# A change to a kernel

A Trainium2 kernel in raw Bass. Each change is traced through the code before it is run; then its result is given, and at the end why.

## The inputs

The reference program's inputs, by name, type and shape:

~~~text
x: float32 [8, 128, 256]
ctx_2048: float32 [8, 128, 256]
L0_xattn_Wi: float32 [768, 16]
L0_xattn_bi: float32 [16]
L0_xattn_Wf: float32 [768, 16]
L0_xattn_bf: float32 [16]
L0_xattn_ln_scale: float32 [256]
L0_ffn_gate_w: float32 [8, 256]
L0_ffn_expert_fc1: float32 [8, 176, 256]
L0_ffn_expert_fc2: float32 [8, 176, 256]
L0_ffn_expert_proj: float32 [8, 256, 176]
L0_ffn_shared_fc1: float32 [704, 256]
L0_ffn_shared_fc2: float32 [704, 256]
L0_ffn_shared_proj: float32 [256, 704]
L0_ffn_shared_gate_w: float32 [1, 256]
~~~

## The kernel

This version passes the check below. Parts that the changes do not touch are left out, as marked.

~~~python
from contextlib import ExitStack
import concourse.bass as bass
from concourse import mybir
# ... lines 4 to 9 stand in the diff
DH = E // NH
NEX, FM, FS = 8, 176, 704
GB = 2
NG = B // GB
TOK = GB * S
NPAIR = NH // 2
NC_SH = -(-FS // P)
NC_EX = NEX * FM // P
SLOTS = NC_SH + NC_EX
REST = FS - (NC_SH - 1) * P
UH = 8
UNITS = GB * NH // UH
UW = UH * S
QSCALE = 2.0 ** 11
# ... lines 24 to 29 stand in the diff
def rows(c):
    return REST if c == NC_SH - 1 else P
def t_order():
    order = []
    for it in range(NG + 1):
# ... lines 35 to 49 left out
    for it in range(NG + 1):
# ... lines 51 to 63 left out
N_SLOT = [10, 14]
X2_SLOT = [12, 16]
R_SLOT = 1
def build(nc, x, ctx_in, wg, bias_g, ln_scale, gate_w, up, down, ident, ident16, select, lower, out):
    T_AT, M_AT = t_order(), m_order()
    with ExitStack() as stack:
        def sb(name, shape, dt=F32):
            return stack.enter_context(nc.sbuf_tensor(name, shape, dt))
        def sem(name):
            return stack.enter_context(nc.semaphore(name))
        def bank(name, shape=(P, 512), dt=F32):
            return stack.enter_context(nc.psum_tensor(name, list(shape), dt))
        x_sb = sb("x_sb", [P, B, E])
        ctx_sb = sb("ctx_sb", [P, B, E])
        id32 = sb("id32", [P, P])
        id16 = sb("id16", [P, P], F16)
        sel = sb("sel", [2 * NEX, NC_EX * P], F16)
        low = sb("low", [P, NEX, NEX])
# ... lines 82 to 106 stand in the diff
        gT = sb("gT", [GB * NH, 2, S])
        gabs = sb("gabs", [GB * NH, 3, S])
        lf = sb("lf", [GB * NH, 2, S])
        aM = sb("aM", [GB * NH, 2, S])
# ... lines 111 to 114 left out
        Z = sb("Z", [P, 3, UH, S])
        Chi = sb("Chi", [P, 2, UH, S], F16)
        Clo = sb("Clo", [P, 2, UH, S], F16)
# ... lines 118 to 143 stand in the diff
        pQK = [bank("pQK0"), bank("pQK1")]
        pPV = bank("pPV")
        pU = [bank("pU0"), bank("pU1")]
        pD = bank("pD")
        in_rows = [sem(f"in_rows{b}") for b in range(B)]
# ... lines 149 to 156 stand in the diff
        act_step = sem("act_step")
        pool_step = sem("pool_step")
        pool_const = sem("pool_const")
        wg_part = sem("wg_part")
        mean_var = sem("mean_var")
# ... lines 162 to 166 left out
        v_one = sem("v_one")
        v_res = sem("v_res")
        v_two = sem("v_two")
        q_ready = sem("q_ready")
        k_ready = sem("k_ready")
        v_ready = sem("v_ready")
        T_full, T_free = sem("T_full"), sem("T_free")
        M_full, M_free = sem("M_full"), sem("M_free")
        qT_ok, kT_ok = sem("qT_ok"), sem("kT_ok")
# ... lines 176 to 182 left out
        qk_ok = sem("qk_ok")
# ... lines 184 to 186 left out
        pv_ok = sem("pv_ok")
        pv_used = sem("pv_used")
        x2_ok = sem("x2_ok")
        x2T_ok = sem("x2T_ok")
        lg_ok = sem("lg_ok")
# ... lines 192 to 194 left out
        cT_ok = sem("cT_ok")
        up_ok = sem("up_ok")
# ... lines 197 to 223 stand in the diff
                    sp.wait_ge(z_ok, UNITS * g)
                sp.dma_start(Grow[0:1, :], Gm[:, g % 2, :]).then_inc(g_row_in[g % 2], 16)
            for b in range(B):
                sp.wait_ge(o_ok, b + 1)
                sp.dma_start(out[b], o_sb[:, b, :]).then_inc(stored, 16)
            sp.wait_ge(stored, 16 * B)
        @block.gpsimd
        def _(pool):
            steps = [0]
            def link(instruction):
                steps[0] += 1
                instruction.then_inc(pool_step, 1)
                pool.wait_ge(pool_step, steps[0])
# ... lines 237 to 242 left out
            def norm_rows(n, count, scale):
                pool.wait_ge(mean_var, count)
                link(pool.tensor_scalar(ve[:, n, 0:1], mv[:, n, 1:2], LN_EPS, scale ** -2, ALU.add, ALU.mult))
                pool.tensor_tensor(rstd[:, n, 0:1], ve[:, n, 0:1], half[:, 0:1], ALU.pow).then_inc(rstd_ok, 1)
            def norm_heads(b, count):
                pool.wait_ge(mean_var, count)
# ... lines 249 to 258 stand in the diff
                    n = UNITS * g + u
                    z = Z[:, n % 3]
# ... lines 261 to 264 left out
                                                  Grow[0:1, u * UW:(u + 1) * UW], P))
                    link(pool.affine_select(out=z, in_=z, compare_op=ALU.is_ge, fill=FAR, base=0,
# ... lines 267 to 275 stand in the diff
            def link(instruction):
                steps[0] += 1
                instruction.then_inc(act_step, 1)
                act.wait_ge(act_step, steps[0])
            act.dma_start(id32[:, :], ident).then_inc(in_const, 16)
            act.dma_start(id16[:, :], ident16).then_inc(in_const, 16)
            act.dma_start(wg_in[:, :, :], wg).then_inc(in_wg, 16)
            act.dma_start(bias_sb[:, :], bias_g.partition_broadcast(P)).then_inc(in_wg, 16)
            act.dma_start(lnsc[:, :], ln_scale.partition_broadcast(P)).then_inc(in_late, 16)
            act.dma_start(gw[:, :, :], gate_w).then_inc(in_late, 16)
            act.dma_start(sel[:, :], select).then_inc(in_late, 16)
            act.dma_start(low[:, :, :], lower).then_inc(in_late, 16)
            def operands(b):
                r = b % 2
                act.wait_ge(q_scaled, b + 1)
                if b >= 2:
                    act.wait_ge(T_full, T_AT["k", b - 2])
                q = qs[:, r, :].rearrange("p (h i) -> p h i", i=DH).unsqueeze(2).to_broadcast([P, NH, 2, DH])
                act.activation(q3[:, r, :, 0:2, :], q, ACT.Copy).then_inc(q_hi, 1)
                act.wait_ge(k_pow, b + 1)
# ... lines 296 to 311 stand in the diff
                act.wait_ge(gT_ok, g + 1)
                link(act.activation(gabs[:, 0, :], gT[:, 1, :], ACT.Abs))
                link(act.activation(gabs[:, 1, :], gabs[:, 0, :], ACT.Exp, scale=-1.0))
                act.activation(gabs[:, 2, :], gabs[:, 1, :], ACT.Ln, bias=1.0).then_inc(gln_ok, 1)
            def gate_columns(g):
# ... lines 317 to 319 left out
                act.activation(a_tm[:, g % 2, :], pM[:, 0:GB * NH], ACT.Copy).then_inc(a_ok, 1)
                link(act.activation(eM[:, g % 2, :], pM[:, 64:64 + GB * NH], ACT.Exp, scale=-1.0))
                act.wait_ge(a_ok, g + 1)
                act.sem_inc(M_free, 1)
            def decays(n):
                act.wait_ge(z_ok, n + 1)
                z = Z[:, n % 3].rearrange("p h s -> p (h s)")
                act.activation(z, z, ACT.Exp, scale=-1.0).then_inc(D_ok, 1)
            def high_scores(n):
                act.wait_ge(C_ok, 2 * n + 2)
# ... lines 330 to 342 stand in the diff
                act.wait_ge(nmx_ok, g + 1)
                for b in range(GB):
                    act.activation(ex[:, g % 2, b, 0:NEX], lg[:, g % 2, b, 0:NEX], ACT.Exp,
# ... lines 346 to 358 stand in the diff
                        if k < GB:
# ... lines 360 to 366 left out
                        for u in range(UNITS):
                            if k == UNIT_SLOT[u]:
                                decays(UNITS * it + u)
                            if k == UNIT_SLOT[u] + 1:
# ... lines 371 to 381 stand in the diff
            stats = [0]
            def link(instruction):
                steps[0] += 1
                instruction.then_inc(dve_step, 1)
                dve.wait_ge(dve_step, steps[0])
            def gate_weights():
                dve.wait_ge(in_wg, 32)
                wi = wg_in[:, :, :].rearrange("p w (j n) -> p w j n", j=NPAIR)
                link(dve.tensor_tensor(wi[:, 1], wi[:, 1], wi[:, 2], ALU.add))
                link(dve.tensor_copy(wg_sb[:, :, :, 0, :], wi[:, 0:2]))
                link(dve.tensor_tensor(wg_r[:, :, :, :], wi[:, 0:2], wg_sb[:, :, :, 0, :], ALU.subtract))
# ... lines 393 to 398 stand in the diff
                stats[0] += 1
                dve.wait_ge(mean_var, stats[0])
                dve.wait_ge(rstd_ok, stats[0])
            def operands(b):
                r = b % 2
                dve.wait_ge(in_rows[b], 32)
# ... lines 405 to 408 left out
                dve.reciprocal(pw[:, b, 2:3], pw[:, b, 1:2]).then_inc(k_pow, 1)
# ... lines 410 to 413 left out
                dve.tensor_scalar(qs[:, r, :], x_sb[:, b, :], mv[:, b, 0:1], rstd[:, b, 0:1],
                                  ALU.subtract, ALU.mult).then_inc(q_scaled, 1)
                c = ctx_sb[:, b, :].rearrange("p (h i) -> p h i", i=DH)
                dve.wait_ge(k_hi, b + 1)
# ... lines 418 to 442 stand in the diff
                g, r = b // 2, b % 2
                dve.wait_ge(M_full, M_AT["gates", b])
                link(dve.tensor_reduce(gred[:, r], pM[:, 0:192].rearrange("p (a s i) -> p a i s", a=2, s=3),
                                       AX.X, ALU.add))
                dve.sem_inc(M_free, 1)
# ... lines 448 to 451 left out
                dve.scalar_tensor_tensor(out=g_tm[:, g % 2, :, r, :],
                                         in0=gred[:, r, 0, :].rearrange("p (a h) -> p a h", a=2),
                                         scalar=1.0 / QSCALE, in1=gt1[:, r, :].rearrange("p (a h) -> p a h", a=2),
                                         op0=ALU.mult, op1=ALU.add).then_inc(gates_ok, 1)
# ... lines 456 to 482 left out
            def low_scores(n):
                dve.wait_ge(Chi_ok, n + 1)
                dve.wait_ge(C_ok, 2 * n + 2)
                if n >= 2:
                    dve.wait_ge(pv_ok, n - 1)
                dve.tensor_tensor(Clo[:, n % 2], Z[:, n % 3], Chi[:, n % 2], ALU.subtract).then_inc(Clo_ok, 1)
            def head_sums(n):
                dve.wait_ge(pv_ok, n + 1)
                r, h0 = (n // 2) % 2, (n % 2) * UH
# ... lines 492 to 494 left out
                dve.tensor_copy(rs[:, r, h0:h0 + UH], pv[:, :, 3 * DH]).then_inc(pv_used, 1)
                dve.wait_ge(pv_used, n + 1)
            def out_norm(b):
# ... lines 498 to 500 left out
                dve.wait_ge(M_free, M_AT["aT", g])
                link(dve.scalar_tensor_tensor(out=nrm[:, r, 0, :], in0=rs[:, r, :], scalar=-1.0, in1=rs[:, r, :],
                                              op0=ALU.mult, op1=ALU.max))
                link(dve.scalar_tensor_tensor(out=nrm[:, r, 1, :], in0=e, scalar=OUTSCALE, in1=nrm[:, r, 0, :],
# ... lines 505 to 534 stand in the diff
                dve.tensor_reduce(nmx[:, r, :], l, AX.X, ALU.max, negate=True).then_inc(nmx_ok, 1)
# ... lines 536 to 542 stand in the diff
                    link(dve.tensor_tensor(beat, gt, eq, ALU.add))
                    link(dve.tensor_reduce(rank[:, r, 0, b, :], beat, AX.X, ALU.add))
# ... lines 545 to 555 left out
            def route_columns(g):
                dve.wait_ge(T_full, T_AT["cT", g])
                dve.tensor_copy(cT[:, g % 2, :], pT16[0:2 * NEX, 0:TOK]).then_inc(cT_ok, 1)
                dve.wait_ge(cT_ok, g + 1)
                dve.sem_inc(T_free, 1)
# ... lines 561 to 594 stand in the diff
                    if it > 0:
                        if k == 2 and it > 1:
                            final_out(it - 2)
                    if it < NG:
# ... lines 599 to 603 left out
                            gates(GB * it + k - 2)
# ... lines 605 to 610 stand in the diff
                            if k == UNIT_SLOT[u] + 1:
# ... lines 612 to 616 left out
                    if it > 0:
# ... lines 618 to 621 left out
                            route(it - 1)
# ... lines 623 to 630 stand in the diff
            def fill_T(key):
                if T_AT[key] > 1:
                    pe.wait_ge(T_free, T_AT[key] - 1)
            def fill_M(key):
                if M_AT[key] > 1:
                    pe.wait_ge(M_free, M_AT[key] - 1)
            def columns(b):
# ... lines 638 to 640 left out
                for j in range(NPAIR):
                    last = pe.transpose(pT16[:, j * S:(j + 1) * S],
                                        q3[:, r, 2 * j:2 * j + 2].rearrange("p h s i -> p (h s i)"), id16[:, :])
                last.then_inc(T_full, 1)
                pe.wait_ge(k_ready, b + 1)
                fill_T(("k", b))
                for j in range(NPAIR):
                    last = pe.transpose(pT16[:, j * S:(j + 1) * S],
                                        k3[:, r, 2 * j:2 * j + 2].rearrange("p h s i -> p (h s i)"), id16[:, :])
                last.then_inc(T_full, 1)
            def gates(b):
                fill_M(("gates", b))
                pe.wait_ge(qT_ok, b + 1)
# ... lines 654 to 660 stand in the diff
            def gate_rows(g):
                fill_M(("gT", g))
                pe.wait_ge(gates_ok, GB * (g + 1))
                for a in range(2):
                    last = pe.transpose(pM[0:GB * NH, a * S:(a + 1) * S],
                                        g_tm[:, g % 2, a].rearrange("p b h -> p (b h)"), id32[:, :])
                last.then_inc(M_full, 1)
            def gate_columns(g):
                fill_M(("aT", g))
                pe.wait_ge(aM_ok, g + 1)
                for a in range(2):
                    last = pe.transpose(pM[:, 64 * a:64 * a + GB * NH], aM[:, a, :], id32[0:GB * NH, 0:GB * NH])
                last.then_inc(M_full, 1)
            def scores(n):
                b, h0 = n // 2, (n % 2) * UH
                for e in range(2):
                    if n >= 1:
# ... lines 678 to 685 stand in the diff
                pe.wait_ge(Clo_ok, n + 1)
                pe.wait_ge(Chi_ok, n + 1)
                if n % 2 == 0:
                    pe.wait_ge(v_ready, 2 * (b + 1))
                if n >= 1:
# ... lines 691 to 712 stand in the diff
                pe.wait_ge(c16_ok, g + 1)
                for b in range(GB):
                    last = pe.transpose(pT16[0:2 * NEX, b * S:(b + 1) * S],
                                        c16[:, g % 2, b].rearrange("p s e -> p (s e)"), id16[:, :])
                last.then_inc(T_full, 1)
            def expert_up(g, c):
                n = SLOTS * g + c
                m = rows(c)
# ... lines 721 to 733 stand in the diff
                pe.wait_ge(cT_ok, g + 1)
                for e in range(min(2, SLOTS - c)):
                    f = c - NC_SH + e
                    last = pe.matmul(pT[:, e * TOK:(e + 1) * TOK], sel[:, f * P:(f + 1) * P], cT[:, g % 2, :],
                                     start=True, stop=True)
                last.then_inc(T_full, 1)
# ... lines 740 to 757 stand in the diff
            pe.wait_ge(wg_part, 1)
            for it in range(NG + 1):
                for k in range(SLOTS):
                    if it > 1 and k < 2:
                        expert_down(it - 2, SLOTS - 2 + k)
                    if it < NG:
# ... lines 764 to 776 left out
                        for b in range(GB):
                            if k == X2_SLOT[b]:
# ... lines 779 to 784 stand in the diff
                            route_columns(it - 1)
                        expert_up(it - 1, k)
                        if k >= NC_SH and (k - NC_SH) % 2 == 0:
# ... lines 788 to 799 left out
def layouts(a):
# ... lines 801 to 814 left out
    up = np.zeros((2, SLOTS * P, E), np.float32)
# ... lines 816 to 819 left out
    down = np.zeros((SLOTS * P, E), np.float32)
# ... lines 821 to 835 left out
~~~

## The check

Each version is built for the chip and then run in the instruction-level simulator with its race detector on. The run must end, and the outputs must be finite and agree with the reference within bounds. A version can fail by a data race, a semaphore race, a deadlock, NaN or inf, wrong values, a read of memory that it has not written, or a refusal by the build. The simulator fills memory that was never written with NaN and refuses most reads of bytes that still belong to an earlier tile.

## Change 1, to the kernel above

~~~diff
--- before.py
+++ after.py
@@ -4,6 +4,7 @@
 import numpy as np
 F32, F16, BF16, I32 = mybir.dt.float32, mybir.dt.float16, mybir.dt.bfloat16, mybir.dt.int32
 ALU, ACT, AX = mybir.AluOpType, mybir.ActivationFunctionType, mybir.AxisListType
+MAX = bass.bass_isa.ReduceOp.max
 P = 128
 B, S, E = 8, 128, 256
 NH = 16
@@ -24,6 +25,10 @@
 CSCALE = 2.0 ** -3
 OUTSCALE = QSCALE * CSCALE * DH ** 0.5
 WSCALE = 2.0 ** 15
+MSCALE = 2.0 ** 14
+UPSCALE = QSCALE * MSCALE
+HSCALE = 2.0 ** -3
+DNSCALE = HSCALE * MSCALE
 LN_EPS, EPS = 1e-5, 1e-6
 FAR = 1e30
 VW = 52
@@ -82,25 +87,34 @@
         bias_sb = sb("bias_sb", [P, 2 * NH])
         lnsc = sb("lnsc", [P, E])
         gw = sb("gw", [P, 2, NEX + 1])
+        gwr = sb("gwr", [P, 2, NEX + 1])
+        gw3 = sb("gw3", [P, 2, 3, NEX + 1], BF16)
         wg_in = sb("wg_in", [P, 3, NPAIR * 2 * NH])
         wg_sb = sb("wg_sb", [P, 2, NPAIR, 3, 2 * NH], BF16)
         wg_r = sb("wg_r", [P, 2, NPAIR, 2 * NH])
         w_up = sb("w_up", [P, SLOTS, 2, 2, P])
         w_dn = sb("w_dn", [P, SLOTS, E])
+        up16 = sb("up16", [P, SLOTS, 2, 2, 2, P], F16)
+        dn16 = sb("dn16", [P, SLOTS, 2, E], F16)
+        wmax = sb("wmax", [P, 2, 2])
+        wall = sb("wall", [P, 2, 2])
+        wpow = sb("wpow", [P, 2, 2])
+        wmul = sb("wmul", [P, 2, 2])
+        unscale = sb("unscale", [P, 2, 2])
         half = sb("half", [P, NH])
         ones = sb("ones", [GB * NH, S])
         st6 = sb("st6", [P, 2, 6])
         mv = sb("mv", [P, 2 * B, 2])
-        ve = sb("ve", [P, 2 * B, NH])
-        rstd = sb("rstd", [P, 2 * B, NH])
+        ve = sb("ve", [P, 2 * B, 1])
+        rstd = sb("rstd", [P, 2 * B, 1])
         pw = sb("pw", [P, B, 3])
         qs = sb("qs", [P, 2, E])
         q3 = sb("q3", [P, 2, NH, 4, DH], F16)
         k3 = sb("k3", [P, 2, NH, 4, DH], F16)
-        v5 = sb("v5", [P, 4, NH, VW], BF16)
-        vr = sb("vr", [P, 2, NH, DH])
-        qT = sb("qT", [P, 4, NPAIR, S], F16)
-        kT = sb("kT", [P, 4, NPAIR, S], F16)
+        v5 = sb("v5", [P, 2, NH, VW], BF16)
+        vr = sb("vr", [P, NH, DH])
+        qT = sb("qT", [P, 2, NPAIR, S], F16)
+        kT = sb("kT", [P, 2, NPAIR, S], F16)
         gred = sb("gred", [P, 2, 2, 2 * NH])
         gt1 = sb("gt1", [P, 2, 2 * NH])
         g_tm = sb("g_tm", [P, 2, 2, GB, NH])
@@ -118,26 +132,30 @@
         U = sb("U", [P, 2, NH, DH])
         rs = sb("rs", [P, 2, NH])
         nrm = sb("nrm", [P, 2, 4, NH])
-        hh = sb("hh", [P, 2, NH, DH])
-        hm = sb("hm", [P, 2, NH, DH])
-        hsq = sb("hsq", [P, 2, NH, DH])
+        hh = sb("hh", [P, NH, DH])
+        hm = sb("hm", [P, NH, DH])
         hst = sb("hst", [P, 2, 2, NH])
-        x1 = sb("x1", [P, B, E])
-        x2 = sb("x2", [P, 2, E])
-        x2T = sb("x2T", [P, 2, 2, TOK])
+        x1 = x_sb
+        x2hl = sb("x2hl", [P, 2, 2, E], F16)
+        lgs = sb("lgs", [P, 2, GB, NEX + 1])
         lg = sb("lg", [P, 2, GB, NEX + 1])
         nmx = sb("nmx", [P, 2, GB])
         ex = sb("ex", [P, 2, GB, NEX + 1])
         esum = sb("esum", [P, 2, GB, 2])
         rcp = sb("rcp", [P, 2, GB, 2])
-        cmpt = sb("cmpt", [P, 2, 3, GB, NEX * NEX])
+        cmpt = sb("cmpt", [P, 3, GB, NEX * NEX])
         rank = sb("rank", [P, 2, 2, GB, NEX])
         c16 = sb("c16", [P, 2, GB, 2, NEX], F16)
-        cT = sb("cT", [2 * NEX, 2, TOK], F16)
-        s_ff = sb("s_ff", [P, 2, TOK])
-        p_ff = sb("p_ff", [P, 2, TOK])
-        h_ff = sb("h_ff", [P, 3, TOK])
-        y_sb, o_sb = x_sb, x1
+        gate = sb("gate", [P, 2, GB, 1])
+        early = w_up[:, 0:NC_SH].rearrange("p c w k f -> p (c w k f)")
+        x2 = early[:, 0:2 * E].rearrange("p (r e) -> p r e", r=2)
+        h_ff = early[:, 512:1024].rearrange("p (r t) -> p r t", r=2)
+        x2T = early[:, 1024:2048].bitcast(F16).rearrange("p (r a k t) -> p r a k t", r=2, a=2, k=2)
+        h16 = early[:, 2048:2816].bitcast(F16).rearrange("p (r a t) -> p r a t", r=3, a=2)
+        cT = early[0:2 * NEX, 2816:3072].bitcast(F16).rearrange("p (r t) -> p r t", r=2)
+        s_ff = wg_in[:, 0:2, :]
+        p_ff = wg_r[:, :, :, :].rearrange("p w j n -> p w (j n)")
+        y_sb, o_sb = x_sb, ctx_sb
         pT = bank("pT")
         pT16 = pT[:, :].bitcast(F16)
         pM = bank("pM")
@@ -149,8 +167,8 @@
         in_const = sem("in_const")
         in_wg = sem("in_wg")
         in_late = sem("in_late")
-        in_up = [sem(f"in_up{c}") for c in range(SLOTS)]
-        in_dn = [sem(f"in_dn{c}") for c in range(3)]
+        in_up = [sem(f"in_up{p}") for p in range(2)]
+        in_dn = [sem(f"in_dn{p}") for p in range(2)]
         g_row_in = [sem("g_row_in0"), sem("g_row_in1")]
         stored = sem("stored")
         dve_step = sem("dve_step")
@@ -197,27 +215,37 @@
         s_ok = sem("s_ok")
         h_ok = sem("h_ok")
         dn_used = sem("dn_used")
+        x2_hi = sem("x2_hi")
+        x2lo_ok = sem("x2lo_ok")
+        hf_ok = sem("hf_ok")
+        hhi_ok = sem("hhi_ok")
+        wmax_ok = sem("wmax_ok")
+        wall_ok = sem("wall_ok")
+        wmul_ok = sem("wmul_ok")
+        whi_ok = sem("whi_ok")
+        wlo_ok = sem("wlo_ok")
+        gw_ok = sem("gw_ok")
         y_ok = sem("y_ok")
         o_ok = sem("o_ok")
         block = stack.enter_context(nc.Block())
         def bc(ap, n):
             return ap.unsqueeze(2).to_broadcast([ap.shape[0], ap.shape[1], n])
-        def dn_part(c):
-            return min(c // 6, 2)
+        PART = [(0, NC_SH), (NC_SH, SLOTS)]
+        def part(c):
+            return int(c >= NC_SH)
         @block.sync
         def _(sp):
             for b in range(GB):
                 sp.dma_start(x_sb[:, b, :], x[b]).then_inc(in_rows[b], 16)
                 sp.dma_start(ctx_sb[:, b, :], ctx_in[b]).then_inc(in_rows[b], 16)
-            for b in range(GB, B):
-                sp.dma_start(x_sb[:, b, :], x[b]).then_inc(in_rows[b], 16)
-                sp.dma_start(ctx_sb[:, b, :], ctx_in[b]).then_inc(in_rows[b], 16)
-            for c in range(SLOTS):
-                sp.dma_start(w_up[:, c], up[c]).then_inc(in_up[c], 16)
-                if c in (1, 6, 12):
-                    n = (1, 6, 12).index(c)
-                    lo, hi = 6 * n, min(6 * n + 6, SLOTS)
-                    sp.dma_start(w_dn[:, lo:hi, :], down[:, lo:hi, :]).then_inc(in_dn[n], 16)
+            for p, (lo, hi) in enumerate(PART):
+                mid = (lo + hi) // 2
+                for c0, c1 in ((lo, mid), (mid, hi)):
+                    sp.dma_start(w_up[:, c0:c1], up[c0:c1].rearrange("c p w k f -> p c w k f")).then_inc(in_up[p], 16)
+                sp.dma_start(w_dn[:, lo:hi, :], down[:, lo:hi, :]).then_inc(in_dn[p], 16)
+                for b in (range(GB, 2 * GB), range(2 * GB, B))[p]:
+                    sp.dma_start(x_sb[:, b, :], x[b]).then_inc(in_rows[b], 16)
+                    sp.dma_start(ctx_sb[:, b, :], ctx_in[b]).then_inc(in_rows[b], 16)
             for g in range(NG):
                 sp.wait_ge(aM_ok, g + 1)
                 if g >= 1:
@@ -249,10 +277,15 @@
                 link(pool.tensor_scalar(hst[:, b % 2, 1, :], hst[:, b % 2, 1, :], 1.0 / DH, EPS, ALU.mult, ALU.add))
                 pool.tensor_tensor(hst[:, b % 2, 1, :], hst[:, b % 2, 1, :], half[:, :], ALU.pow)\
                     .then_inc(rstd_ok, 1)
+            def weight_max(p):
+                pool.wait_ge(wmax_ok, 2 * (p + 1))
+                pool.partition_all_reduce(wall[:, p, :], wmax[:, p, :], P, MAX).then_inc(wall_ok, 1)
             for g in range(NG):
                 stats = 6 * g
                 for b in range(GB):
                     norm_rows(GB * g + b, stats + b + 1, QSCALE)
+                if g == 0:
+                    weight_max(0)
                 pool.wait_ge(g_row_in[g % 2], 16 * (g // 2 + 1))
                 pool.wait_ge(a_ok, g + 1)
                 for u in range(UNITS):
@@ -267,9 +300,11 @@
                                             pattern=[[0, UH], [1, S]], channel_multiplier=-1))
                     pool.tensor_tensor(z, z, bc(a_tm[:, g % 2, u * UH:(u + 1) * UH], S), ALU.subtract)\
                         .then_inc(z_ok, 1)
+                if g == 0:
+                    weight_max(1)
                 for b in range(GB):
                     norm_heads(GB * g + b, stats + 3 + 2 * b)
-                    norm_rows(B + GB * g + b, stats + 4 + 2 * b, 1.0)
+                    norm_rows(B + GB * g + b, stats + 4 + 2 * b, QSCALE)
         @block.scalar
         def _(act):
             steps = [0]
@@ -296,16 +331,16 @@
                 c = ctx_sb[:, b, :].rearrange("p (h i) -> p h i", i=DH)
                 act.activation(k3[:, r, :, 0:4:2, :], c.unsqueeze(2).to_broadcast([P, NH, 2, DH]), ACT.Copy,
                                scale=pw[:, b, 2:3]).then_inc(k_hi, 1)
-                if b >= 4:
-                    act.wait_ge(pv_ok, (b - 3) * 2)
-                act.activation(v5[:, b % 4, :, 0:DH], c, ACT.Copy, scale=pw[:, b, 1:2]).then_inc(v_one, 1)
+                if b >= 2:
+                    act.wait_ge(pv_ok, (b - 1) * 2)
+                act.activation(v5[:, b % 2, :, 0:DH], c, ACT.Copy, scale=pw[:, b, 1:2]).then_inc(v_one, 1)
                 act.wait_ge(v_res, b + 1)
-                act.activation(v5[:, b % 4, :, DH:2 * DH], vr[:, r], ACT.Copy).then_inc(v_two, 1)
+                act.activation(v5[:, b % 2, :, DH:2 * DH], vr[:, :, :], ACT.Copy).then_inc(v_two, 1)
             def k_columns(b):
                 act.wait_ge(T_full, T_AT["k", b])
-                if b >= 4:
-                    act.wait_ge(qk_ok, (b - 3) * 4)
-                act.activation(kT[:, b % 4].rearrange("p j s -> p (j s)"), pT16, ACT.Copy).then_inc(kT_ok, 1)
+                if b >= 2:
+                    act.wait_ge(qk_ok, (b - 1) * 4)
+                act.activation(kT[:, b % 2].rearrange("p j s -> p (j s)"), pT16, ACT.Copy).then_inc(kT_ok, 1)
                 act.wait_ge(kT_ok, b + 1)
                 act.sem_inc(T_free, 1)
             def forget_logs(g):
@@ -330,13 +365,23 @@
                 if n >= 2:
                     act.wait_ge(pv_ok, n - 1)
                 act.activation(Chi[:, n % 2], Z[:, n % 3], ACT.Copy).then_inc(Chi_ok, 1)
+            def high_weights(c):
+                p = part(c)
+                act.wait_ge(wmul_ok, p + 1)
+                act.activation(up16[:, c, 0], w_up[:, c], ACT.Copy, scale=wmul[:, p, 0:1]).then_inc(whi_ok, 1)
+                act.activation(dn16[:, c, 0, :], w_dn[:, c, :], ACT.Copy, scale=wmul[:, p, 1:2]).then_inc(whi_ok, 1)
+            def high_rows(b):
+                act.wait_ge(x2_ok, b + 1)
+                if b >= 2:
+                    act.wait_ge(T_full, T_AT["x2", b - 2])
+                act.activation(x2hl[:, b % 2, 0, :], x2[:, b % 2, :], ACT.Copy).then_inc(x2_hi, 1)
             def x2_columns(b):
                 act.wait_ge(T_full, T_AT["x2", b])
                 g = b // 2
                 if g >= 2:
                     act.wait_ge(up_ok, SLOTS * (g - 1))
-                o = x2T[:, g % 2, :, (b % 2) * S:(b % 2 + 1) * S]
-                act.activation(o, pT[:, 0:2 * S].rearrange("p (k s) -> p k s", k=2), ACT.Copy).then_inc(x2T_ok, 1)
+                o = x2T[:, g % 2, :, :, (b % 2) * S:(b % 2 + 1) * S].rearrange("p a k s -> p (a k) s")
+                act.activation(o, pT16[:, 0:4 * S].rearrange("p (k s) -> p k s", k=4), ACT.Copy).then_inc(x2T_ok, 1)
                 act.wait_ge(x2T_ok, b + 1)
                 act.sem_inc(T_free, 1)
             def route_exps(g):
@@ -346,13 +391,21 @@
                                    bias=nmx[:, g % 2, b:b + 1], accum_out=esum[:, g % 2, b, 0:1]).then_inc(ex_ok, 1)
                     act.activation(ex[:, g % 2, b, NEX:NEX + 1], lg[:, g % 2, b, NEX:NEX + 1], ACT.Exp,
                                    scale=-1.0).then_inc(ex_ok, 1)
-            def silu(g, c):
+            def gate_tanh(g, c):
                 n = SLOTS * g + c
                 act.wait_ge(up_ok, n + 1)
                 if n >= 2:
-                    act.wait_ge(h_ok, n - 1)
+                    act.wait_ge(hf_ok, n - 1)
                 m = rows(c)
-                act.activation(s_ff[0:m, n % 2, :], pU[n % 2][0:m, 0:TOK], ACT.Silu).then_inc(s_ok, 1)
+                act.activation(s_ff[0:m, n % 2, :], pU[n % 2][0:m, 0:TOK], ACT.Tanh,
+                               scale=unscale[0:m, part(c), 0:1]).then_inc(s_ok, 1)
+            def high_features(g, c):
+                n = SLOTS * g + c
+                m = rows(c)
+                act.wait_ge(hf_ok, n + 1)
+                if n >= 3:
+                    act.wait_ge(dn_used, n - 2)
+                act.activation(h16[0:m, n % 3, 0, :], h_ff[0:m, n % 2, :], ACT.Copy).then_inc(hhi_ok, 1)
             for it in range(NG + 1):
                 for k in range(SLOTS):
                     if it < NG:
@@ -371,11 +424,21 @@
                                 high_scores(UNITS * it + u)
                         for b in range(GB):
                             if k == X2_SLOT[b]:
+                                high_rows(GB * it + b)
                                 x2_columns(GB * it + b)
                     if it > 0:
                         if k == R_SLOT:
                             route_exps(it - 1)
-                        silu(it - 1, k)
+                        gate_tanh(it - 1, k)
+                        if it > 1 or k > 0:
+                            high_features(it - 1 - (k == 0), (k - 1) % SLOTS)
+                    if it == 0 and k == 8:
+                        for c in range(NC_SH):
+                            high_weights(c)
+                    if it == 1:
+                        for c in range(NC_SH + 2 * k, min(NC_SH + 2 * k + 2, SLOTS)):
+                            high_weights(c)
+            high_features(NG - 1, SLOTS - 1)
         @block.vector
         def _(dve):
             steps = [0]
@@ -393,6 +456,41 @@
                 link(dve.tensor_copy(wg_sb[:, :, :, 1, :], wg_r[:, :, :, :]))
                 dve.tensor_tensor(wg_sb[:, :, :, 2, :], wg_r[:, :, :, :], wg_sb[:, :, :, 1, :], ALU.subtract)\
                     .then_inc(wg_part, 1)
+            def route_weights():
+                dve.wait_ge(in_late, 64)
+                link(dve.tensor_copy(gw3[:, :, 0, :], gw[:, :, :]))
+                link(dve.tensor_tensor(gwr[:, :, :], gw[:, :, :], gw3[:, :, 0, :], ALU.subtract))
+                link(dve.tensor_copy(gw3[:, :, 1, :], gwr[:, :, :]))
+                dve.tensor_tensor(gw3[:, :, 2, :], gwr[:, :, :], gw3[:, :, 1, :], ALU.subtract).then_inc(gw_ok, 1)
+            def weight_sizes(p):
+                lo, hi = PART[p]
+                dve.wait_ge(in_up[p], 32)
+                dve.tensor_reduce(wmax[:, p, 0:1], w_up[:, lo:hi].rearrange("p c w k f -> p (c w k f)"), AX.X,
+                                  ALU.max, apply_absolute_value=True).then_inc(wmax_ok, 1)
+                dve.wait_ge(in_dn[p], 16)
+                dve.tensor_reduce(wmax[:, p, 1:2], w_dn[:, lo:hi].rearrange("p c e -> p (c e)"), AX.X,
+                                  ALU.max, apply_absolute_value=True).then_inc(wmax_ok, 1)
+            def weight_scales(p):
+                dve.wait_ge(wall_ok, p + 1)
+                link(dve.tensor_scalar(wall[:, p, :], wall[:, p, :], 1e-30, None, ALU.max))
+                link(dve.tensor_scalar(wpow[:, p, :].bitcast(I32), wall[:, p, :].bitcast(I32), 0x7F800000, None,
+                                       ALU.bitwise_and))
+                link(dve.reciprocal(wmul[:, p, :], wpow[:, p, :]))
+                link(dve.tensor_scalar(wmul[:, p, :], wmul[:, p, :], MSCALE, None, ALU.mult))
+                link(dve.tensor_scalar(unscale[:, p, 0:1], wpow[:, p, 0:1], 0.5 / UPSCALE, None, ALU.mult))
+                link(dve.tensor_scalar(unscale[:, p, 1:2], wpow[:, p, 0:1], wpow[:, p, 0:1], 1 / DNSCALE,
+                                       ALU.mult, ALU.mult))
+                dve.tensor_scalar(unscale[:, p, 1:2], unscale[:, p, 1:2], wpow[:, p, 1:2], None,
+                                  ALU.mult).then_inc(wmul_ok, 1)
+            def low_weights(c):
+                p = part(c)
+                dve.wait_ge(whi_ok, 2 * c + 2)
+                dve.scalar_tensor_tensor(out=up16[:, c, 1].rearrange("p w k f -> p (w k f)"),
+                                         in0=w_up[:, c].rearrange("p w k f -> p (w k f)"), scalar=wmul[:, p, 0:1],
+                                         in1=up16[:, c, 0].rearrange("p w k f -> p (w k f)"),
+                                         op0=ALU.mult, op1=ALU.subtract).then_inc(wlo_ok, 1)
+                dve.scalar_tensor_tensor(out=dn16[:, c, 1, :], in0=w_dn[:, c, :], scalar=wmul[:, p, 1:2],
+                                         in1=dn16[:, c, 0, :], op0=ALU.mult, op1=ALU.subtract).then_inc(wlo_ok, 1)
             def row_stats(n, source):
                 link(dve.bn_stats(st6[:, 0, :], source))
                 dve.bn_aggr(mv[:, n, :], st6[:, 0, :]).then_inc(mean_var, 1)
@@ -418,25 +516,25 @@
                 dve.scalar_tensor_tensor(out=k3[:, r, :, 1, :], in0=c, scalar=pw[:, b, 2:3], in1=k3[:, r, :, 0, :],
                                          op0=ALU.mult, op1=ALU.subtract).then_inc(k_ready, 1)
                 dve.wait_ge(v_one, b + 1)
-                if b >= 2:
-                    dve.wait_ge(v_ready, b - 1)
-                dve.scalar_tensor_tensor(out=vr[:, r], in0=c, scalar=pw[:, b, 1:2], in1=v5[:, b % 4, :, 0:DH],
+                if b >= 1:
+                    dve.wait_ge(v_ready, 2 * b)
+                dve.scalar_tensor_tensor(out=vr[:, :, :], in0=c, scalar=pw[:, b, 1:2], in1=v5[:, b % 2, :, 0:DH],
                                          op0=ALU.mult, op1=ALU.subtract).then_inc(v_res, 1)
                 q = qs[:, r, :].rearrange("p (h i) -> p h i", i=DH)
                 dve.wait_ge(q_hi, b + 1)
                 dve.wait_ge(q_scaled, b + 1)
                 dve.tensor_tensor(q3[:, r, :, 2, :], q, q3[:, r, :, 0, :], ALU.subtract).then_inc(q_ready, 1)
-                dve.tensor_copy(v5[:, b % 4, :, 3 * DH:3 * DH + 1], pw[:, b, 1:2].unsqueeze(1).to_broadcast([P, NH, 1]))\
+                dve.tensor_copy(v5[:, b % 2, :, 3 * DH:3 * DH + 1], pw[:, b, 1:2].unsqueeze(1).to_broadcast([P, NH, 1]))\
                     .then_inc(v_ready, 1)
                 dve.wait_ge(v_two, b + 1)
                 dve.wait_ge(v_res, b + 1)
-                dve.tensor_tensor(v5[:, b % 4, :, 2 * DH:3 * DH], vr[:, r], v5[:, b % 4, :, DH:2 * DH],
+                dve.tensor_tensor(v5[:, b % 2, :, 2 * DH:3 * DH], vr[:, :, :], v5[:, b % 2, :, DH:2 * DH],
                                   ALU.subtract).then_inc(v_ready, 1)
             def q_columns(b):
                 dve.wait_ge(T_full, T_AT["q", b])
-                if b >= 4:
-                    dve.wait_ge(qk_ok, (b - 3) * 4)
-                dve.tensor_copy(qT[:, b % 4].rearrange("p j s -> p (j s)"), pT16).then_inc(qT_ok, 1)
+                if b >= 2:
+                    dve.wait_ge(qk_ok, (b - 1) * 4)
+                dve.tensor_copy(qT[:, b % 2].rearrange("p j s -> p (j s)"), pT16).then_inc(qT_ok, 1)
                 dve.wait_ge(qT_ok, b + 1)
                 dve.sem_inc(T_free, 1)
             def gates(b):
@@ -505,30 +603,34 @@
                                               op0=ALU.mult, op1=ALU.max))
                 link(dve.tensor_scalar(nrm[:, r, 2, :], nrm[:, r, 1, :], OUTSCALE * EPS, None, ALU.add))
                 link(dve.reciprocal(nrm[:, r, 3, :], nrm[:, r, 2, :]))
-                link(dve.tensor_tensor(hh[:, r], U[:, r], bc(nrm[:, r, 3, :], DH), ALU.mult))
-                link(dve.tensor_reduce(hst[:, r, 0, :], hh[:, r], AX.X, ALU.add))
-                link(dve.scalar_tensor_tensor(out=hm[:, r], in0=bc(hst[:, r, 0, :], DH), scalar=-1.0 / DH,
-                                              in1=hh[:, r], op0=ALU.mult, op1=ALU.add))
-                link(dve.tensor_tensor(hsq[:, r], hm[:, r], hm[:, r], ALU.mult))
-                dve.tensor_reduce(hst[:, r, 1, :], hsq[:, r], AX.X, ALU.add).then_inc(mean_var, 1)
+                link(dve.tensor_tensor(hh[:, :, :], U[:, r], bc(nrm[:, r, 3, :], DH), ALU.mult))
+                link(dve.tensor_reduce(hst[:, r, 0, :], hh[:, :, :], AX.X, ALU.add))
+                link(dve.scalar_tensor_tensor(out=hm[:, :, :], in0=bc(hst[:, r, 0, :], DH), scalar=-1.0 / DH,
+                                              in1=hh[:, :, :], op0=ALU.mult, op1=ALU.add))
+                link(dve.tensor_tensor(hh[:, :, :], hm[:, :, :], hm[:, :, :], ALU.mult))
+                dve.tensor_reduce(hst[:, r, 1, :], hh[:, :, :], AX.X, ALU.add).then_inc(mean_var, 1)
                 stats[0] += 1
                 dve.wait_ge(mean_var, stats[0])
                 dve.wait_ge(rstd_ok, stats[0])
-                link(dve.tensor_tensor(hh[:, r], hm[:, r], bc(hst[:, r, 1, :], DH), ALU.mult))
+                link(dve.tensor_tensor(hh[:, :, :], hm[:, :, :], bc(hst[:, r, 1, :], DH), ALU.mult))
                 dve.wait_ge(in_late, 64)
-                h = hh[:, r].rearrange("p h i -> p (h i)")
+                h = hh[:, :, :].rearrange("p h i -> p (h i)")
                 link(dve.tensor_tensor(h, h, lnsc[:, :], ALU.mult))
                 link(dve.tensor_tensor(x1[:, b, :], x_sb[:, b, :], h, ALU.add))
                 row_stats(B + b, x1[:, b, :])
-                if b >= 2:
-                    dve.wait_ge(T_full, T_AT["x2", b - 2])
                 dve.tensor_scalar(x2[:, r, :], x1[:, b, :], mv[:, B + b, 0:1], rstd[:, B + b, 0:1],
                                   ALU.subtract, ALU.mult).then_inc(x2_ok, 1)
+                dve.wait_ge(x2_ok, b + 1)
+                dve.wait_ge(x2_hi, b + 1)
+                dve.tensor_tensor(x2hl[:, r, 1, :], x2[:, r, :], x2hl[:, r, 0, :], ALU.subtract).then_inc(x2lo_ok, 1)
             def logits(b):
                 dve.wait_ge(M_full, M_AT["logits", b])
-                dve.tensor_copy(lg[:, (b // 2) % 2, b % 2, :], pM[:, 0:NEX + 1]).then_inc(lg_ok, 1)
+                o = (b // 2) % 2
+                link(dve.tensor_reduce(lgs[:, o, b % 2, :], pM[:, 0:3 * (NEX + 1)].rearrange("p (s e) -> p e s", s=3),
+                                       AX.X, ALU.add))
+                dve.sem_inc(M_free, 1)
+                dve.tensor_scalar(lg[:, o, b % 2, :], lgs[:, o, b % 2, :], 1 / QSCALE, None, ALU.mult).then_inc(lg_ok, 1)
                 dve.wait_ge(lg_ok, b + 1)
-                dve.sem_inc(M_free, 1)
             def route(g):
                 r = g % 2
                 l = lg[:, r, :, 0:NEX]
@@ -536,7 +638,7 @@
                 for b in range(GB):
                     lj = l[:, b, :].unsqueeze(1).to_broadcast([P, NEX, NEX])
                     le = l[:, b, :].unsqueeze(2).to_broadcast([P, NEX, NEX])
-                    gt, eq, beat = (cmpt[:, r, i, b, :].rearrange("p (e j) -> p e j", j=NEX) for i in range(3))
+                    gt, eq, beat = (cmpt[:, i, b, :].rearrange("p (e j) -> p e j", j=NEX) for i in range(3))
                     link(dve.tensor_tensor(gt, lj, le, ALU.is_gt))
                     link(dve.tensor_tensor(eq, lj, le, ALU.is_equal))
                     link(dve.tensor_tensor(eq, eq, low[:, :, :], ALU.mult))
@@ -561,34 +663,50 @@
             def features(g, c):
                 n = SLOTS * g + c
                 m = rows(c)
-                up2 = pU[n % 2][0:m, TOK:2 * TOK]
+                up1, up2 = pU[n % 2][0:m, 0:TOK], pU[n % 2][0:m, TOK:2 * TOK]
                 dve.wait_ge(s_ok, n + 1)
-                if n >= 3:
-                    dve.wait_ge(dn_used, n - 2)
+                if n >= 2:
+                    dve.wait_ge(h_ok, n - 1)
+                t, h = s_ff[0:m, n % 2, :], h_ff[0:m, n % 2, :]
+                p = p_ff[0:m, n % 2, :]
                 if c < NC_SH:
-                    dve.tensor_tensor(h_ff[0:m, n % 3, :], s_ff[0:m, n % 2, :], up2, ALU.mult).then_inc(h_ok, 1)
+                    link(dve.scalar_tensor_tensor(out=p, in0=t, scalar=1.0, in1=up1, op0=ALU.add, op1=ALU.mult))
+                    dve.scalar_tensor_tensor(out=h, in0=p, scalar=0.5 * HSCALE / UPSCALE ** 2, in1=up2,
+                                             op0=ALU.mult, op1=ALU.mult).then_inc(hf_ok, 1)
                     return
                 e = (c - NC_SH) % 2
                 dve.wait_ge(T_full, T_AT["cw", g, c - e])
-                link(dve.scalar_tensor_tensor(out=p_ff[:, n % 2, :], in0=pT[:, e * TOK:(e + 1) * TOK],
-                                              scalar=1.0 / WSCALE, in1=s_ff[:, n % 2, :], op0=ALU.mult, op1=ALU.mult))
+                link(dve.scalar_tensor_tensor(out=p, in0=t, scalar=1.0, in1=pT[:, e * TOK:(e + 1) * TOK],
+                                              op0=ALU.add, op1=ALU.mult))
                 if e == 1 or c == SLOTS - 1:
                     dve.sem_inc(T_free, 1)
-                dve.tensor_tensor(h_ff[:, n % 3, :], p_ff[:, n % 2, :], up2, ALU.mult).then_inc(h_ok, 1)
+                link(dve.scalar_tensor_tensor(out=p, in0=p, scalar=0.5 * HSCALE / UPSCALE ** 2 / WSCALE, in1=up1,
+                                              op0=ALU.mult, op1=ALU.mult))
+                dve.tensor_tensor(h, p, up2, ALU.mult).then_inc(hf_ok, 1)
+            def low_features(g, c):
+                n = SLOTS * g + c
+                m = rows(c)
+                dve.wait_ge(hf_ok, n + 1)
+                dve.wait_ge(hhi_ok, n + 1)
+                dve.tensor_tensor(h16[0:m, n % 3, 1, :], h_ff[0:m, n % 2, :], h16[0:m, n % 3, 0, :],
+                                  ALU.subtract).then_inc(h_ok, 1)
             def shared_out(g):
                 dve.wait_ge(dn_used, SLOTS * g + NC_SH)
                 for b in range(GB):
                     n = GB * g + b
+                    link(dve.tensor_scalar(gate[:, g % 2, b, :], rcp[:, g % 2, b, 1:2], unscale[:, 0, 1:2], None,
+                                           ALU.mult))
                     dve.scalar_tensor_tensor(out=y_sb[:, n, :], in0=pD[:, b * E:(b + 1) * E],
-                                             scalar=rcp[:, g % 2, b, 1:2], in1=x1[:, n, :],
+                                             scalar=gate[:, g % 2, b, :], in1=x1[:, n, :],
                                              op0=ALU.mult, op1=ALU.add).then_inc(y_ok, 1)
             def final_out(g):
                 dve.wait_ge(dn_used, SLOTS * (g + 1))
                 dve.wait_ge(y_ok, GB * (g + 1))
                 for b in range(GB):
                     n = GB * g + b
-                    dve.tensor_tensor(o_sb[:, n, :], y_sb[:, n, :], pD[:, b * E:(b + 1) * E], ALU.add)\
-                        .then_inc(o_ok, 1)
+                    dve.scalar_tensor_tensor(out=o_sb[:, n, :], in0=pD[:, b * E:(b + 1) * E],
+                                             scalar=unscale[:, 1, 1:2], in1=y_sb[:, n, :],
+                                             op0=ALU.mult, op1=ALU.add).then_inc(o_ok, 1)
             gate_weights()
             for it in range(NG + 1):
                 for k in range(SLOTS):
@@ -605,6 +723,23 @@
                         if k == 4:
                             gate_rows(it)
                             gate_scans(it)
+                        if it == 0:
+                            if k == 1:
+                                route_weights()
+                            if k == 2:
+                                weight_sizes(0)
+                            if k == 5:
+                                weight_scales(0)
+                            if k == 7:
+                                weight_sizes(1)
+                            if k == 9:
+                                for c in range(NC_SH):
+                                    low_weights(c)
+                            if k == 13:
+                                weight_scales(1)
+                    if it == 1:
+                        for c in range(NC_SH + 2 * k, min(NC_SH + 2 * k + 2, SLOTS)):
+                            low_weights(c)
                         for u in range(UNITS):
                             if k == UNIT_SLOT[u]:
                                 scores(UNITS * it + u)
@@ -623,8 +758,11 @@
                         if k == R_SLOT + 1:
                             route_columns(it - 1)
                         features(it - 1, k)
+                        if it > 1 or k > 0:
+                            low_features(it - 1 - (k == 0), (k - 1) % SLOTS)
                         if k == NC_SH + 1:
                             shared_out(it - 1)
+            low_features(NG - 1, SLOTS - 1)
             final_out(NG - 1)
         @block.tensor
         def _(pe):
@@ -654,7 +792,7 @@
                 pe.wait_ge(kT_ok, b + 1)
                 for w, operand in enumerate((qT, kT)):
                     for j in range(NPAIR):
-                        last = pe.matmul(pM[:, 96 * w:96 * w + 96], operand[:, b % 4, j, :],
+                        last = pe.matmul(pM[:, 96 * w:96 * w + 96], operand[:, b % 2, j, :],
                                          wg_sb[:, w, j].rearrange("p s n -> p (s n)"),
                                          start=(j == 0), stop=(j == NPAIR - 1))
                 last.then_inc(M_full, 1)
@@ -678,8 +816,8 @@
                         pe.wait_ge(C_ok, 2 * (n - 1) + e + 1)
                     for i in range(UH // 2):
                         j, base = (h0 + 2 * i) // 2, 64 * e
-                        last = pe.matmul(pQK[e][:, i * S:(i + 1) * S], kT[base:base + 3 * DH, b % 4, j, :],
-                                         qT[base:base + 3 * DH, b % 4, j, :], start=True, stop=True)
+                        last = pe.matmul(pQK[e][:, i * S:(i + 1) * S], kT[base:base + 3 * DH, b % 2, j, :],
+                                         qT[base:base + 3 * DH, b % 2, j, :], start=True, stop=True)
                     last.then_inc(qk_ok, 1)
             def outputs(n):
                 b, h0 = n // 2, (n % 2) * UH
@@ -691,22 +829,24 @@
                     pe.wait_ge(pv_used, n)
                 for i in range(UH):
                     o = pPV[:, 64 * i:64 * i + 3 * DH + 1]
-                    v = v5[:, b % 4, h0 + i, 0:3 * DH + 1]
+                    v = v5[:, b % 2, h0 + i, 0:3 * DH + 1]
                     pe.matmul(o, Chi[:, n % 2, i, :], v, start=True, stop=False)
                     last = pe.matmul(o, Clo[:, n % 2, i, :], v, start=False, stop=True)
                 last.then_inc(pv_ok, 1)
             def x2_columns(b):
                 fill_T(("x2", b))
-                pe.wait_ge(x2_ok, b + 1)
-                for kk in range(2):
-                    last = pe.transpose(pT[:, kk * S:(kk + 1) * S], x2[:, b % 2, kk * P:(kk + 1) * P], id32[:, :])
+                pe.wait_ge(x2lo_ok, b + 1)
+                for i in range(4):
+                    last = pe.transpose(pT16[:, i * S:(i + 1) * S],
+                                        x2hl[:, b % 2, i // 2, (i % 2) * P:(i % 2 + 1) * P], id16[:, :])
                 last.then_inc(T_full, 1)
             def logits(b):
                 fill_M(("logits", b))
                 pe.wait_ge(x2T_ok, b + 1)
-                for kk in range(2):
-                    last = pe.matmul(pM[:, 0:NEX + 1], x2T[:, (b // 2) % 2, kk, (b % 2) * S:(b % 2 + 1) * S],
-                                     gw[:, kk, :], start=(kk == 0), stop=(kk == 1))
+                for i in range(4):
+                    last = pe.matmul(pM[:, 0:3 * (NEX + 1)],
+                                     x2T[:, (b // 2) % 2, i // 2, i % 2, (b % 2) * S:(b % 2 + 1) * S],
+                                     gw3[:, i % 2].rearrange("p s e -> p (s e)"), start=(i == 0), stop=(i == 3))
                 last.then_inc(M_full, 1)
             def route_columns(g):
                 fill_T(("cT", g))
@@ -721,13 +861,15 @@
                 if c == 0:
                     pe.wait_ge(x2T_ok, GB * (g + 1))
                 if g == 0:
-                    pe.wait_ge(in_up[c], 16)
+                    pe.wait_ge(wlo_ok, 2 * c + 2)
                 if n >= 2:
-                    pe.wait_ge(h_ok, n - 1)
+                    pe.wait_ge(hf_ok, n - 1)
                 for w in range(2):
                     for kk in range(2):
-                        last = pe.matmul(pU[n % 2][0:m, w * TOK:(w + 1) * TOK], w_up[:, c, w, kk, 0:m],
-                                         x2T[:, g % 2, kk, :], start=(kk == 0), stop=(kk == 1))
+                        for i, (a, t) in enumerate(((0, 0), (0, 1), (1, 0))):
+                            last = pe.matmul(pU[n % 2][0:m, w * TOK:(w + 1) * TOK], up16[:, c, a, w, kk, 0:m],
+                                             x2T[:, g % 2, t, kk, :], start=(kk == 0 and i == 0),
+                                             stop=(kk == 1 and i == 2))
                 last.then_inc(up_ok, 1)
             def weight_rows(g, c):
                 fill_T(("cw", g, c))
@@ -740,18 +882,17 @@
             def expert_down(g, c):
                 n = SLOTS * g + c
                 m = rows(c)
-                if g == 0 and c % 6 == 0 and c < 18:
-                    pe.wait_ge(in_dn[dn_part(c)], 16)
                 if c == 0 and g > 0:
                     pe.wait_ge(o_ok, GB * g)
                 if c == NC_SH:
                     pe.wait_ge(y_ok, GB * (g + 1))
                 pe.wait_ge(h_ok, n + 1)
                 for b in range(GB):
-                    first = b == 0 and c in (0, NC_SH)
-                    last = pe.matmul(pD[:, b * E:(b + 1) * E], h_ff[0:m, n % 3, b * S:(b + 1) * S],
-                                     w_dn[0:m, c, :], start=first, stop=c in (NC_SH - 1, SLOTS - 1),
-                                     skip_group_check=True)
+                    for i, (a, t) in enumerate(((0, 0), (0, 1), (1, 0))):
+                        first = b == 0 and i == 0 and c in (0, NC_SH)
+                        last = pe.matmul(pD[:, b * E:(b + 1) * E], h16[0:m, n % 3, a, b * S:(b + 1) * S],
+                                         dn16[0:m, c, t, :], start=first,
+                                         stop=c in (NC_SH - 1, SLOTS - 1) and i == 2, skip_group_check=True)
                 last.then_inc(dn_used, 1)
             pe.wait_ge(in_const, 32)
             pe.wait_ge(pool_const, 6)
@@ -779,6 +920,8 @@
                                 x2_columns(GB * it + b)
                     if it > 0:
                         if k == 0:
+                            if it == 1:
+                                pe.wait_ge(gw_ok, 1)
                             for b in range(GB):
                                 logits(GB * (it - 1) + b)
                         if k == R_SLOT + 1:
~~~

### Trace

1. The hunks, in order.
- Constants: MAX, MSCALE, UPSCALE, HSCALE, DNSCALE.
- Buffers: new gwr, gw3, up16, dn16, wmax, wall, wpow, wmul, unscale, x2hl, lgs, gate. ve and rstd shrink, and v5/qT/kT go from four slots to two. vr, hh, hm, cmpt become single. x1 aliases x_sb, o_sb aliases ctx_sb. x2, h_ff, x2T, h16, cT live in w_up[:, 0:6]; s_ff in wg_in, p_ff in wg_r.
- Semaphores: in_up and in_dn become two each; ten new ones from x2_hi to gw_ok.
- Sync: weights load in two parts, with later rows between them.
- Pool: weight_max(0), weight_max(1), norm scale QSCALE.
- Scalar: two-slot waits, high_weights, high_rows, x2_columns on pT16, gate_tanh, high_features.
- Vector functions: route_weights, weight_sizes, weight_scales, low_weights, out_norm, logits, features, low_features, shared_out, final_out.
- Vector main loop: an `if it == 0:` block, then an `if it == 1:` block placed before `for u in range(UNITS):`.
- Tensor: slot indices, split products for x2, up and down, and waits on wlo_ok, hf_ok, gw_ok.

2. Constants. NC_SH = ceil(704/128) = 6, NC_EX = 8*176/128 = 11, SLOTS = 17, NG = 4, UNITS = 4, REST = 64, UW = 1024.

3. Do the views in `early` fit? w_up[:, 0:6] is 6*512 = 3072 fp32. x2 takes 0:512, h_ff 512:1024. x2T takes 1024 fp32 = 2048 fp16 = 2*2*2*256. h16 takes 768 fp32 = 1536 fp16 = 3*2*256. cT takes 256 fp32 = 512 fp16 = 2*256. They are disjoint and end at 3072. This closes.

4. Space, in bytes per partition. x_sb and ctx_sb 16384; id32, id16, sel, low, bias_sb, lnsc, gw, gwr, gw3 5244; wg_in, wg_sb, wg_r 8192; w_up, w_dn, up16, dn16 104448; ones, qs, q3, k3 10752; v5, vr 4352; qT, kT 8192; gT, gabs, lf, aM 4608; Z, Chi, Clo 20480; U, hh, hm 4096; x2hl 2048; cmpt 1536; small tiles about 3632. That is 193964. Grow's declaration is omitted, but its indices reach 4096 fp32, so 16384 more: 210348. The Trainium skill gives about 208 KiB usable, 212992. Gm, a_tm and eM are declared in omitted lines; if Gm is [32, 2, 128] with a_tm and eM at 256 each, the total is 211884. It fits on that reading, though the exact total cannot be formed.

5. Load counts. Each in_up[p] gets two DMAs, 32, and the reader waits `in_up[p], 32`, the full total. in_dn[p] gets one, 16. Partial completions of two DMAs cannot meet a wait for the whole sum. This closes.

6. weight_sizes gives two wmax_ok per part; Pool waits 2*(p+1). wall_ok is raised once per part and weight_scales waits p+1. For p = 0 sizes come at k = 2 and scales at k = 5; Pool needs only norm_rows first. wmul_ok follows on the last instruction, with every earlier one linked, so high_weights waiting `wmul_ok, p + 1` sees wmul and unscale. This closes.

7. whi_ok counts two per chunk: high_weights(0..5) at it 0, k 8 gives 12, and low_weights(5) waits 12. wlo_ok reaches 12 for chunk 5, and expert_up waits 2c+2. At it 1, k = 0 both engines handle c = 6, 7; k = 4 handles 14, 15; k = 5 handles 16. expert_up(0, 6) at k = 6 waits 14. The counts agree, provided both engines reach these lines.

8. The Vector main loop, by indentation. Before the change the text is `if it < NG:` at 20 columns, its body at 24, and `for u in range(UNITS):` at 24 belongs to that body. The change inserts at 20 columns:
`if it == 1:`
`    for c in range(NC_SH + 2 * k, min(NC_SH + 2 * k + 2, SLOTS)):`
`        low_weights(c)`
and the unchanged `for u in range(UNITS):` at 24 follows directly. Does that loop still belong to `if it < NG`? No: a line at 20 columns closed that block. The loop is now the second statement of `if it == 1:`. It runs only for it = 1, with scores(4..7), and never for it = 0, 2, 3. Following omitted lines at 24 columns up to `if it > 0:` would be captured too.

9. Did the Scalar block suffer likewise? There `if it == 0 and k == 8` and `if it == 1` stand after the `if it > 0` body, at the end of the k loop, with nothing following inside. Its unit loop `if k == UNIT_SLOT[u] + 1: high_scores(UNITS * it + u)` stays in `if it < NG`. It still runs for it = 0.

10. Consequence for it = 0. On Scalar, high_scores(0) executes `act.wait_ge(C_ok, 2 * n + 2)`, that is C_ok >= 2. C_ok marks the products that Vector's scores(n) puts in Z. The body of that function is omitted, but no printed Scalar, Pool or Tensor line raises C_ok, and both Tensor (`pe.wait_ge(C_ok, 2 * (n - 1) + e + 1)`) and Scalar wait on it. scores(0) is called only in the captured loop, so C_ok stays 0 and Scalar stops at high_scores(0).

11. Could Vector reach it = 1 and raise C_ok through scores(4)? If high_scores(0) precedes k = 8 on Scalar, high_weights(0) never runs and Vector stops at k = 9 on `whi_ok, 2`. If it comes later, Vector may get through it = 0, but at it = 1, k = 0 it calls low_weights(6), which waits whi_ok >= 14. Scalar issues those increments only at it = 1, beyond its blocked wait. low_weights(6) stands before the `for u` loop. Vector therefore never reaches scores(4), wherever UNIT_SLOT lies.

12. Tensor: outputs(0) waits `Clo_ok, 1`. Clo_ok comes from Vector's low_scores(0), a unit function whose call line is omitted but whose slot test `k == UNIT_SLOT[u] + 1` sits in the captured loop. pv_ok is then never raised and nothing downstream frees Vector or Scalar. Sync's output stores wait o_ok, which never comes.

13. Can another fault come first? Pool's weight_max(1) waits wmax_ok 4, given at k = 7, and harms nothing. The reuse of w_up[:, 0:6] by x2 lies behind out_norm, which needs pv_ok; that is not reached. p_ff and s_ff are written only at it = 1, in features, behind the blocked wait. q_columns(2) waits qk_ok >= 4, and only at it = 1.

14. The v5 ring: act waits `pv_ok, (b - 1) * 2` for b >= 2, two units per b, so the two-slot count is right. vr waits v_ready 2b, the last read of the previous b. Both close.

15. logits: pM takes 27 columns and four matmuls, start only at i = 0 and stop at i = 3; x2hl and gw3 are fp16 and bf16 in SBUF, and the output is fp32 in PSUM. Nothing here fails before the stall.

16. Weighing. The capture of the unit loop by `if it == 1:` is certain on every schedule: Scalar waits for C_ok 2, which only the dropped Vector calls raise, and Vector then waits on Scalar's whi_ok. The space total is near the limit but appears to fit. No race or bad read is met earlier. The forecast is a deadlock in the first group.

Verdict before the run: it deadlocks (chance of passing: 2 in 100).

### Result

The version deadlocked.

~~~text
DeadlockException: Deadlock detected!
simulate(): machine quiescent with 29 timeline(s) still parked — deadlock:
  core 0 I-1266: parked on SemWait { wait: SyncWait { sync_type: semaphore, id: 172, ant_name: Some("whi_ok"), wait_mode: sem_ge_imm, wait_value: Some(2), wait_reg: None }, receive_overhead_ns: 7 }
  core 0 I-145: parked on SemWait { wait: SyncWait { sync_type: semaphore, id: 150, ant_name: Some("Chi_ok"), wait_mode: sem_ge_imm, wait_value: Some(1), wait_reg: None }, receive_overhead_ns: 8 }
  core 0 I-2805: parked on SemWait { wait: SyncWait { sync_type: semaphore, id: 151, ant_name: Some("Clo_ok"), wait_mode: sem_ge_imm, wait_value: Some(1), wait_reg: None }, receive_overhead_ns: 12 }
[cut]
~~~

## Trying a fix

Steps 8 to 12 found it: `whi_ok` 2 is `low_weights(0)`, `Clo_ok` 1 fits `outputs(0)`; the `Chi_ok` 1 waiter is unprinted and the list is cut. Unit calls must return to `it < NG`, with `low_weights` after `route`. `out_norm` also needs `high_rows` at its likely `N_SLOT`.

~~~diff
--- before.py
+++ after.py
@@ -424,6 +424,7 @@
                                 high_scores(UNITS * it + u)
                         for b in range(GB):
+                            if k == N_SLOT[b]:
+                                high_rows(GB * it + b)
                             if k == X2_SLOT[b]:
-                                high_rows(GB * it + b)
                                 x2_columns(GB * it + b)
                     if it > 0:
@@ -738,7 +739,4 @@
                             if k == 13:
                                 weight_scales(1)
-                    if it == 1:
-                        for c in range(NC_SH + 2 * k, min(NC_SH + 2 * k + 2, SLOTS)):
-                            low_weights(c)
                         for u in range(UNITS):
                             if k == UNIT_SLOT[u]:
@@ -763,4 +761,7 @@
                         if k == NC_SH + 1:
                             shared_out(it - 1)
+                    if it == 1:
+                        for c in range(NC_SH + 2 * k, min(NC_SH + 2 * k + 2, SLOTS)):
+                            low_weights(c)
             low_features(NG - 1, SLOTS - 1)
             final_out(NG - 1)
~~~

Every group runs its units again, and `low_weights` follows `route`, as `high_weights` follows `route_exps`. Chunk 6 is still split at slot 0, before `expert_up` needs it at slot 6. With `high_rows` at slot 12, `out_norm` at slot 10 would block `features` 10, which Scalar's slot 11 awaits; slots 10 and 14 break that cycle. The slot of `out_norm` is likely only. Untested numerics, aliases and the near-full SBUF remain the risks. Chance of passing: 76 in 100.

The patched version passed the check.

The pass confirms both moves together; neither ran alone, so the need for `high_rows` at slots 10 and 14 is unproven. It cures the fault, keeps all of the change and adds no wait. The slots of `out_norm` and `route` were guessed from left-out lines. "near-full SBUF remain the risks" is false: the failing version had already been built, and the patch allocates nothing. The patched version was not run on a chip.

## Why change 1 failed

Python's indentation decides the case: a statement at a shallower column ends the block, and deeper lines after it join the new one. Before the change nothing stood between `gate_scans(it)` and the unit loop, so `if it < NG:` reached it.

The second fault, likely and not shown by a run, is a cycle between two in-order engines: a producer must not be placed behind a wait that its own consumer serves later. Before the change `out_norm` had no `x2_hi` wait.

The debugging page of the Trainium skill names unsatisfiable waits as a cause of hangs, so a chip would hang too.

The trace in hindsight. The forecast was right. Step 8 decided it and step 10 carried it to Scalar. The park on `whi_ok` settles step 11's open branch: Scalar stopped before `high_weights(0)`.

Step 13 is false in "p_ff and s_ff are written only at it = 1, in features": `s_ff` is written by Scalar's `gate_tanh`, and the code has both written at it = 1 to 4. Step 15 names the wrong operand in "x2hl and gw3 are fp16 and bf16 in SBUF": the dtypes are right, but the matmul of `logits` reads `x2T`, also fp16, and `gw3`.

Steps 4, 10 and 12 lean on left-out lines; the failing version was built and ran, which settles the space doubt. The trace never tested `high_rows` at slots 12 and 16 against the `x2_hi` wait in `out_norm`. The patched version moves it, but no run shows that this second deadlock would have come. Nor did the trace ask whether `low_weights` may stand before `route`. If `route` runs at slot `R_SLOT`, then with `low_weights` directly before it Vector would wait in `low_weights(8)` for `high_weights(8)`, while Scalar waited in `route_exps` for the `nmx_ok` of `route`. That call's slot is left out and no run shows this cycle either.

To carry over. When a block is inserted in the middle of an engine's nested Python loop, compare its indentation with the unchanged lines after it, and check that every producer call another engine waits for still runs in each iteration whose waits count on it. For each new wait, check also that the producer does not itself stand behind work that the waiting engine does later.
